# A change to a kernel

A Trainium2 kernel in raw Bass. Each change is traced through the code before it is run; then its result is given, and at the end why.

## The inputs

From the reference program:

~~~python
kernel_name = 'mk_gnn_resnorm_d2_gnn_r8_46cb7a'
~~~

The reference program's inputs, by name, type and shape:

~~~text
x: float32 [6250, 256]
src: int32 [106250]
dst: int32 [106250]
L0_gnn_hyperedge_attr: float32 [1250, 256]
L0_gnn_W: float32 [256, 256]
L0_gnn_att: float32 [1, 8, 64]
L1_gnn_W_gc: float32 [256, 256]
L1_gnn_b_gc: float32 [256]
L1_gnn_W_res: float32 [256, 256]
L1_gnn_b_res: float32 [256]
L1_gnn_Wg: float32 [256, 64]
L1_gnn_bg: float32 [64]
L1_gnn_w1: float32 [64, 256, 512]
L1_gnn_b1: float32 [64, 512]
L1_gnn_w2: float32 [64, 512, 256]
L1_gnn_b2: float32 [64, 256]
L1_gnn_gamma: float32 [256]
L1_gnn_beta: float32 [256]
~~~

## The kernel

This version passes the check below. Parts that the changes do not touch are left out, as marked.

~~~python
from contextlib import ExitStack
import concourse.bass as bass
from concourse import mybir
F32 = mybir.dt.float32
F16 = mybir.dt.float16
BF16 = mybir.dt.bfloat16
I32 = mybir.dt.int32
I16 = mybir.dt.int16
ALU = mybir.AluOpType
ACT = mybir.ActivationFunctionType
X = mybir.AxisListType.X
P = 128
NODES, FEAT = 6250, 256
NTILE = -(-NODES // P)
# ... lines 15 to 22 left out
NT = -(-2 * (EDGES // PAIR + NTILE) // 16) * 16
NTM = 4 * P
HEADS, CH = 8, 32
HYPER = 1250
# ... lines 27 to 29 left out
BANK = 512
# ... lines 31 to 41 left out
        self.eng, self.sem, self.base, self.n = eng, sem, 0, 0
# ... lines 43 to 57 left out
        self.sem, self.total = sem, 0
# ... lines 59 to 89 left out
def phase_rank(nc, k):
    with ExitStack() as ctx:
        sb = lambda n, s, d: ctx.enter_context(nc.sbuf_tensor(n, s, d))
        ps = lambda n, s, d: ctx.enter_context(nc.psum_tensor(n, s, d))
        sem = k.sem
# ... lines 95 to 141 left out
        block = ctx.enter_context(nc.Block())
# ... lines 143 to 146 left out
        def _(sp):
            sp.wait_ge(s_kset, 1)
            for j, e in enumerate((k.src, k.dst)):
                sp.dma_start(key[:, j, 0:EFULL], e[0:P * EFULL].rearrange("(p t) -> p t", t=EFULL)).then_inc(s_keys, 16)
                sp.dma_start(key[0:EREST, j, EFULL:EFULL + 1], e[P * EFULL:EDGES].rearrange("(p t) -> p t", t=1)).then_inc(s_keys, 16)
            sp.wait_ge(s_fillr, 1)
            sp.dma_start(k.SS.rearrange("(p t) c -> p t c", p=P), fill[:, :, :]).then_inc(s_fill, 16)
            sp.wait_ge(s_tabs, 1)
            for j in range(3):
                sp.dma_start(k.tab[j, :].rearrange("(p t) -> p t", p=P), tabi[:, j, :]).then_inc(s_out, 16)
            sp.wait_ge(s_out, stored)
# ... lines 158 to 185 left out
        def _(act):
            act.wait_ge(s_const, 8)
            act.activation(upper16[:, :], k.upper[:, :], ACT.Copy).then_inc(s_u16, 1)
# ... lines 189 to 276 left out
def phase_project(nc, k):
    with ExitStack() as ctx:
        sb = lambda n, s, d: ctx.enter_context(nc.sbuf_tensor(n, s, d))
        ps = lambda n, s, d: ctx.enter_context(nc.psum_tensor(n, s, d))
        sem = k.sem
# ... lines 282 to 284 left out
        xT = sb("xT", [P, 2, 2, P], F32)
# ... lines 286 to 288 left out
        pT = ps("pT", [P, 2, 2, P], F32)
        pX = ps("pX", [P, 2, BANK], F32)
        pC = ps("pC", [P, BANK], F32)
        s_w = sem("w_loaded")
# ... lines 293 to 297 left out
        s_mm = sem("projected")
# ... lines 299 to 303 left out
        idle = k.idle
        block = ctx.enter_context(nc.Block())
        @block.sync
        def _(sp):
# ... lines 308 to 316 left out
            for c in range(HCH):
                t = NTILE + c
                rows = min(P, HYPER - c * P)
# ... lines 320 to 327 left out
        def _(pool):
            scatter = k.sources.on(pool)
            scatter.columns(0, ECOLS)
            scatter.finish()
# ... lines 332 to 355 left out
            def transpose(u, loaded):
                pe.wait_ge(s_x[u], loaded)
                pe.sem_inc(idle["pe"], 1)
                for c in range(2):
                    last = pe.transpose(pT[:, u, c, :], xin[:, u, c * P:(c + 1) * P], k.ident[:, :])
                last.then_inc(s_tr, 1)
# ... lines 362 to 386 left out
        def _(dve):
            o = k.order.on(dve)
            dve.memset(xin[:, :, :], 0.0).then_inc(s_xz, 1)
            dve.wait_ge(s_w, 32)
            def logits(dst, rows, n, half):
                w = attb[:, :, half * CH:(half + 1) * CH].unsqueeze(1).to_broadcast([P, n, HEADS, CH])
                pv = prod[:, 0:n * FEAT].rearrange("p (i h c) -> p i h c", h=HEADS, c=CH)
                o(dve.tensor_tensor(pv, rows.rearrange("p i (h c) -> p i h c", c=CH), w, ALU.mult))
                o(dve.tensor_reduce(dst, pv, X, ALU.add))
            for r in range(NTILE // 7):
                dve.wait_ge(s_cp, 7 * r + 9)
                logits(k.a[:, 7 * r:7 * r + 7, :], k.big1[:, 7 * r:7 * r + 7, :], 7, 0)
            for r in range(2):
                dve.wait_ge(s_cp, NTILE + 5 * r + 7)
                logits(k.bE[:, 5 * r:5 * r + 5, :], eh[:, 5 * r:5 * r + 5, :], 5, 1)
            dve.sem_inc(s_b, 1)
def phase_count(nc, k):
    with ExitStack() as ctx:
        sb = lambda n, s, d: ctx.enter_context(nc.sbuf_tensor(n, s, d))
        sem = k.sem
        Q, U = 4, 4
# ... lines 408 to 417 left out
        s_in, loaded = k.inputs(32)
# ... lines 419 to 421 left out
        s_mm = sem("counted")
# ... lines 423 to 432 left out
        idle = k.idle
        block = ctx.enter_context(nc.Block())
        @block.sync
        def _(sp):
            sp.dma_start(edges[:, :, :], k.SS.rearrange("(p t) c -> p t c", p=P)).then_inc(s_in, 16)
            sp.dma_start(tab[:, :], k.tab[0:1, :]).then_inc(s_in, 16)
            sp.wait_ge(s_z, 7)
            sp.dma_start(k.DS.rearrange("(p t) c -> p t c", p=P), fill[:, :, :]).then_inc(s_fill, 16)
            sp.wait_ge(s_in, loaded)
            with sp.Fori(0, NT // Q) as i:
                for q in range(Q // 2):
                    bucket = sp.value_load(tab[0:1, bass.ds(i * (Q // 2) + q, 1)], min_val=0, max_val=NTILE)
                    sp.wait_ge(s_evac, bucket + 1)
                    sp.sem_inc(s_go, 1)
# ... lines 447 to 470 left out
        def _(dve):
# ... lines 472 to 478 left out
            dve.wait_ge(s_in, loaded)
# ... lines 480 to 489 left out
        def _(pe):
# ... lines 491 to 493 left out
            last.then_inc(s_mm, 1)
            pe.wait_ge(s_mm, 1)
            pe.sem_inc(s_used, U)
            with pe.Fori(0, NT // (U * Q)) as i:
                for u in range(U):
                    n = i * U + u
                    for q in range(Q):
# ... lines 501 to 507 left out
                        last.then_inc(s_mm, 1)
                    pe.wait_ge(s_mm, n * Q + Q + 1)
                    pe.sem_inc(s_used, 1)
        @block.scalar
        def _(act):
            act.sem_inc(s_evac, 1)
            act.wait_ge(s_z, 7)
            act.wait_ge(s_in, loaded)
            def snapshot(b, u):
                ends = act.value_load(k.ends[0:1, bass.ds(b, 1)], min_val=1, max_val=NT)
                act.wait_ge(s_mm, ends + 1)
# ... lines 519 to 521 left out
                act.activation(snap[:, u, :], run[:, 0:HC], ACT.Copy, accum_out=k.degrun[:, bass.ds(b, 1)]).then_inc(s_snap, 1)
                act.wait_ge(s_snap, b + 1)
                act.sem_inc(s_evac, 1)
            def logs(b, u, joined):
                act.wait_ge(s_diff, b + 1)
                act.sem_inc(idle["act"], 1)
                act.activation(lc[:, u, :], lc[:, u, :], ACT.Ln, bias=tiny[:, 0:1]).then_inc(s_ln, 1)
# ... lines 529 to 532 left out
                act.activation(none[:, u, :], lc[:, u, :], ACT.Relu, bias=tiny[:, 1:2], scale=-1e28).then_inc(s_ln, 1)
                act.wait_ge(s_ln, b * 2 + 2)
                act.sem_inc(idle["act"], 1)
                act.activation(lc[:, u, :], lc[:, u, :], ACT.Copy, scale=-1.0).then_inc(s_neg, 1)
                act.wait_ge(s_neg, b + 1)
                act.sem_inc(idle["act"], 1)
                act.dma_start(k.LC[bass.ds(b, 1), :, :].rearrange("a p n -> (a p) n"), lc[:, u, :]).then_inc(s_LC[u], 16)
# ... lines 540 to 555 left out
def phase_softmax(nc, k):
    with ExitStack() as ctx:
        sb = lambda n, s, d: ctx.enter_context(nc.sbuf_tensor(n, s, d))
        ps = lambda n, s, d: ctx.enter_context(nc.psum_tensor(n, s, d))
        sem = k.sem
        HALF = HEADS // 2
# ... lines 562 to 572 left out
        rs = sb("rs", [P, 2, HEADS], F32)
        nt = sb("nt", [P, NTILE, HEADS], F32)
        dinv = sb("dinv", [P, NTILE], F32)
        xs = sb("xs", [P, HEADS, CH], F32)
# ... lines 577 to 591 left out
        idle = k.idle
        block = ctx.enter_context(nc.Block())
        row = lambda t, i: t[:, bass.ds(i, 1), :].rearrange("p a n -> p (a n)")
        @block.sync
        def _(sp):
            sp.dma_start(nb[:, :, :], k.bT[:, 0:HC].partition_broadcast(P)).then_inc(s_b, 16)
            for u in range(2):
                sp.dma_start(lc[:, u, :], k.LC[u, :, :]).then_inc(s_lc[u], 16)
            def load(i, u):
                sp.wait_ge(s_m, i * HEADS + HEADS)
                sp.sem_inc(idle["sp"], 1)
                sp.dma_start(lc[:, u, :], k.LC[bass.ds(i + 2, 1), :, :].rearrange("a p n -> (a p) n")).then_inc(s_lc[u], 16)
            with sp.Fori(0, NTILE // 2 - 1) as i:
                for u in range(2):
                    load(i * 2 + u, u)
            load(NTILE - 3, 0)
        @block.gpsimd
        def _(pool):
            scatter = k.targets.on(pool)
            for h in range(2 * NTILE):
                if h:
                    pool.wait_ge(s_pm, h + 2)
                first = min(EARLY + h * HALVES, ECOLS)
                scatter.columns(first, min(first + HALVES, ECOLS))
            scatter.finish()
        @block.vector
        def _(dve):
# ... lines 619 to 633 left out
            def inverse(i, u, g):
                hs = slice(g * HALF, (g + 1) * HALF)
                dve.wait_ge(s_den, i * 2 + g + 1)
                dve.reciprocal(rs[:, u, hs], den[:, u, hs]).then_inc(s_rs, 1)
            def scale(i, u, g):
                hs = slice(g * HALF, (g + 1) * HALF)
                dve.wait_ge(s_rs, i * 2 + g + 1)
                dve.sem_inc(idle["dve"], 1)
                dve.tensor_tensor(xs[:, hs, :], row(k.big1, i)[:, g * HALF * CH:(g + 1) * HALF * CH].rearrange("p (h c) -> p h c", c=CH),
                                  rs[:, u, hs].unsqueeze(2).to_broadcast([P, HALF, CH]), ALU.mult).then_inc(s_xs, 1)
            def half(i, u, g, before, loaded):
# ... lines 645 to 652 left out
                if g == 0:
                    dve.wait_ge(s_lc[u], loaded)
# ... lines 655 to 686 left out
        def _(act):
# ... lines 688 to 691 left out
            def split(i, u):
                act.activation(ai[:, u, :], row(a2, i), ACT.Copy).then_inc(s_ai, 1)
            def lower(i, u, h, used):
# ... lines 695 to 700 left out
                act.activation(low[:, h % HALF, :], nb[:, h, :], ACT.Identity, bias=ai[:, u, HEADS + h:HEADS + h + 1],
                               scale=0.2).then_inc(s_low, 1)
# ... lines 703 to 707 left out
            def keep(i, u):
# ... lines 709 to 711 left out
                act.activation(row(k.rD, i), rs[:, u, :], ACT.Copy).then_inc(s_kept, 1)
            def half(i, u, g, before, more):
# ... lines 714 to 733 left out
                act.activation(den[:, u, h:h + HALF], asum[:, u, h:h + HALF], ACT.Identity, bias=eps[:, :]).then_inc(s_den, 1)
# ... lines 735 to 766 left out
def phase_messages_back(nc, k):
    with ExitStack() as ctx:
        sb = lambda n, s, d: ctx.enter_context(nc.sbuf_tensor(n, s, d))
        ps = lambda n, s, d: ctx.enter_context(nc.psum_tensor(n, s, d))
        sem = k.sem
        Q, B = 4, 4
        NI = NT // Q
        ROW = FEAT + HEADS
# ... lines 775 to 785 left out
        rows = sb("rowsS", [P, B, Q, ROW], F32)
# ... lines 787 to 792 left out
        s_in, loaded = k.inputs(48)
# ... lines 794 to 810 left out
        s_mm = sem("messages_summed")
        s_add = sem("messages_kept")
        idle = k.idle
        block = ctx.enter_context(nc.Block())
        @block.sync
        def _(sp):
            sp.dma_start(Rl[:, :], k.total[:, 0:HYPER]).then_inc(s_in, 16)
            sp.dma_start(edges[:, :, :], k.SS.rearrange("(p t) c -> p t c", p=P)).then_inc(s_in, 16)
            sp.dma_start(tab[:, :], k.tab[2:3, :]).then_inc(s_in, 16)
            sp.wait_ge(s_oe, HCH // 2 + 1)
            sp.dma_start(k.OEB.rearrange("(c p) n -> p c n", p=P), oeb[:, :, :]).then_inc(s_tb, 16)
        @block.gpsimd
        def _(pool):
            bound = pool.to_reg(HCH * P - 1)
            pool.wait_ge(s_tb, 16)
            pool.wait_ge(s_idx, 1)
            for n in range(NI):
                if n >= B:
                    pool.wait_ge(s_mm, (n - B) * (Q // 2) + Q // 2)
                for q in range(Q):
                    pool.indirect_dma_start(rows[:, n % B, q, :], None, k.OEB[:, :],
                                            bass.IndirectOffsetOnAxis(ap=idx[:, n * Q + q:n * Q + q + 1], axis=0),
                                            bounds_check=bound).then_inc(s_g[n % B], 16)
        @block.tensor
        def _(pe):
            pe.wait_ge(s_in, loaded)
# ... lines 837 to 849 left out
            def transpose(n, u):
                pe.wait_ge(s_oh, n + 1)
                pe.wait_ge(s_Tc, n + 1)
                pe.sem_inc(idle["pe"], 1)
                for q in range(Q):
                    last = pe.transpose(pO[:, u % 2, q, :], oh[:, u % B, q, :], k.ident[:, :])
                last.then_inc(s_T, 1)
# ... lines 857 to 866 left out
            def sums(n, u):
                pe.wait_ge(s_mul, n + 1)
                pe.sem_inc(idle["pe"], 1)
                for q in range(Q):
                    g = q // 2
                    if q % 2 == 0:
                        pe.wait_ge(s_add, n * (Q // 2) + g + 1)
                        pe.sem_inc(idle["pe"], 1)
                    last = pe.matmul(pm[:, (u % 2) * (Q // 2) + g, 0:FEAT], oh[:, u % B, q, :], rows[:, u % B, q, 0:FEAT],
                                     start=(q % 2 == 0), stop=(q % 2 == 1))
                    if q % 2:
                        last.then_inc(s_mm, 1)
# ... lines 879 to 890 left out
            for u in range(B):
                step(NI - B + u, u, B - u)
        @block.scalar
        def _(act):
            act.wait_ge(s_in, loaded)
            for r in range(HCH // 2):
                act.wait_ge(s_tp, r + 1)
                act.activation(oeb[:, 2 * r:2 * r + 2, 0:FEAT], pO[:, r % 2, :, :].rearrange("p (c g) n -> p c (g n)", c=2),
                               ACT.Copy).then_inc(s_oe, 1)
            act.activation(oeb[:, :, FEAT:], k.bE[:, :, :], ACT.Copy).then_inc(s_oe, 1)
            act.sem_inc(s_Tc, 2)
            def buckets(n, u):
                at = [act.value_load(tab[0:1, bass.ds(n * (Q // 2) + q, 1)], min_val=0, max_val=NTILE - 1) for q in range(Q // 2)]
                act.wait_ge(s_U, n + 1)
                act.sem_inc(idle["act"], 1)
                for q in range(Q // 2):
                    act.activation(uq[:, u % 2, q, :, :].rearrange("p s n -> p (s n)"),
                                   u3[:, bass.ds(at[q], 1), :, :].rearrange("p a s n -> p (a s n)"), ACT.Copy).then_inc(s_uq, 1)
            def copy(n, u):
# ... lines 910 to 912 left out
                act.activation(ohT[:, u % 2, :, :], pO[:, u % 2, :, :], ACT.Copy).then_inc(s_Tc, 1)
# ... lines 914 to 929 left out
            with act.Fori(0, NI // B - 1) as i:
                for u in range(B):
                    step(i * B + u, u, B)
            for u in range(B):
                step(NI - B + u, u, B - u)
        @block.vector
        def _(dve):
# ... lines 937 to 946 left out
            dve.memset(k.big1[:, :, :], 0.0).then_inc(s_z, 1)
            dve.wait_ge(s_in, loaded)
            dve.tensor_scalar(idx[:, :], edges[:, :, 1], 0.0, None, ALU.max).then_inc(s_idx, 1)
            dve.wait_ge(s_bc, 1)
            for c, n in banks(0, HYPER):
                o(dve.tensor_scalar(binv[:, c:c + n], pm[:, c // BANK, 0:n], 1.0, None, ALU.max))
# ... lines 953 to 959 left out
            def prepare(n, u):
                dve.tensor_tensor(oh[:, u % B, :, :], k.iota[:, :].unsqueeze(1).to_broadcast([P, Q, P]),
                                  edges[:, bass.ds(n * Q, Q), 0:1].to_broadcast([P, Q, P]), ALU.is_equal).then_inc(s_oh, 1)
            def exponents(n, u, gathered):
                uu = pU[:, u % 2, 0:Q * 2 * HEADS].rearrange("p (q h) -> p q h", q=Q)
                b = rows[:, u % B, :, FEAT:]
# ... lines 966 to 972 left out
            def weigh(n, u):
                r = rows[:, u % B, :, 0:FEAT].rearrange("p q (h c) -> p q h c", c=CH)
                dve.wait_ge(s_e, n + 1)
                dve.tensor_tensor(r, r, w[:, u % 2, :, :].unsqueeze(3).to_broadcast([P, Q, HEADS, CH]), ALU.mult).then_inc(s_mul, 1)
            def buckets(n):
                return [dve.value_load(tab[0:1, bass.ds(n * (Q // 2) + g, 1)], min_val=0, max_val=NTILE - 1) for g in range(Q // 2)]
            def add(n, u, at):
                for g in range(Q // 2):
                    m = k.big1[:, bass.ds(at[g], 1), :].rearrange("p a n -> p (a n)")
# ... lines 982 to 989 left out
            def step(n, u, gathered, more):
                at = buckets(n - 1)
                dve.wait_ge(s_mm, n * (Q // 2))
# ... lines 993 to 999 left out
            def last(n, u, gathered):
                at = buckets(n - 1)
                dve.wait_ge(s_mm, n * (Q // 2))
                dve.sem_inc(idle["dve"], 1)
                if n + 1 < NI:
                    exponents(n + 1, u + 1, gathered)
                add(n - 1, u - 1, at)
                if n + 1 < NI:
                    weigh(n + 1, u + 1)
            with dve.Fori(0, NI // B - 1) as i:
# ... lines 1010 to 1012 left out
                o.leave(NI // B - 1)
            for u in range(1, B + 1):
                last(NI - B + u, u, 16 * Q * (NI // B))
            dve.wait_ge(s_add, NI * (Q // 2) + Q)
def phase_first_norm(nc, k):
    with ExitStack() as ctx:
        sb = lambda n, s, d: ctx.enter_context(nc.sbuf_tensor(n, s, d))
        ps = lambda n, s, d: ctx.enter_context(nc.psum_tensor(n, s, d))
# ... lines 1021 to 1027 stand in the diff
        rstd = sb("rstd", [P, NTILE], F32)
# ... lines 1029 to 1036 stand in the diff
        s_used = sem("xc_used")
        s_dg = sem("degree_ready")
        s_dq = sem("degree_root_ready")
        s_v = sem("variance_ready")
        s_sd = sem("deviation_ready")
        s_n = sem("rows_normalised")
        s_tr = sem("rows_turned")
# ... lines 1044 to 1049 stand in the diff
        rows = lambda t, r, n: t[r * K * P:(r * K + n) * P, :].rearrange("(i p) n -> p i n", p=P)
        @block.sync
        def _(sp):
            def load(r):
                u = r % 2
                if r >= 2:
                    sp.wait_ge(s_used, r - 1)
                full = K if r < NR - 1 else K - 1
                sp.dma_start(xc[:, u, 0:full, :], rows(k.x, r, full)).then_inc(s_x[u], 16)
                if full < K:
                    sp.dma_start(xc[0:LAST, u, full, :], k.x[(NTILE - 1) * P:NODES, :]).then_inc(s_x[u], 16)
# ... lines 1061 to 1068 stand in the diff
            for r in range(NR):
                if r + 2 < NR:
                    load(r + 2)
# ... lines 1072 to 1077 stand in the diff
            pool.tensor_copy(k.idxT[:, :], k.edgesT[:, :, 1]).then_inc(s_gi, 1)
# ... lines 1079 to 1085 stand in the diff
                if t >= 2:
                    pe.wait_ge(s_xT, t - 1)
                for c in range(2):
                    last = pe.transpose(pT[:, u, c * P:(c + 1) * P], k.big1[:, t, c * P:(c + 1) * P], k.ident[:, :])
                last.then_inc(s_tr, 1)
            def multiply(t):
                u = t % 2
# ... lines 1093 to 1100 stand in the diff
                if t + 1 < NTILE:
                    turn(t + 1)
                multiply(t)
        @block.scalar
        def _(act):
            def root(r):
                act.wait_ge(s_v, r + 1)
                act.activation(rstd[:, r * K:(r + 1) * K], rstd[:, r * K:(r + 1) * K], ACT.Sqrt).then_inc(s_sd, 1)
            def copy(t):
                act.wait_ge(s_tr, t + 1)
                if t >= 2:
                    act.wait_ge(s_mm, t - 1)
                act.activation(xT[:, t % 2, :, :].rearrange("p c n -> p (c n)"), pT[:, t % 2, 0:FEAT], ACT.Copy).then_inc(s_xT, 1)
            def scale(t):
                r, c = t // K, t % K
# ... lines 1116 to 1122 stand in the diff
            act.wait_ge(s_dq, 2)
            for t in range(NTILE):
                if t % K == 0 and t // K + 1 < NR:
                    root(t // K + 1)
                copy(t)
                if t:
                    scale(t - 1)
            scale(NTILE - 1)
        @block.vector
        def _(dve):
            o = k.order.on(dve)
            o(dve.tensor_scalar(dsq[:, :], k.deg[:, :], 1.0, None, ALU.max))
            dve.sem_inc(s_dg, 1)
            def statistics(r):
                sl = slice(r * K, (r + 1) * K)
                y = k.big1[:, sl, :]
                yh = y.rearrange("p i (h c) -> p i h c", c=CH)
                o(dve.tensor_tensor(yh, yh, k.rD[:, sl, :].unsqueeze(3).to_broadcast([P, K, HEADS, CH]), ALU.mult))
                dve.wait_ge(s_x[r % 2], 16 * (r // 2 + 1) + (16 if r == NR - 1 else 0))
                o(dve.tensor_tensor(y, y, xc[:, r % 2, :, :], ALU.add))
                dve.sem_inc(s_used, 1)
                for t in range(r * K, (r + 1) * K):
                    last = dve.bn_stats(st[:, t, :], k.big1[:, t, :])
# ... lines 1146 to 1148 left out
                o(last)
                o(dve.tensor_scalar(rstd[:, sl], mv[:, sl, 1], EPS_LN, None, ALU.add))
                dve.sem_inc(s_v, 1)
            def normalise(r):
                sl = slice(r * K, (r + 1) * K)
                dve.wait_ge(s_sd, r + 1)
                o(dve.reciprocal(rstd[:, sl], rstd[:, sl]))
# ... lines 1156 to 1169 stand in the diff
        ps = lambda n, s, d: ctx.enter_context(nc.psum_tensor(n, s, d))
        sem = k.sem
        Q, B = 4, 4
# ... lines 1173 to 1200 stand in the diff
        block = ctx.enter_context(nc.Block())
# ... lines 1202 to 1220 stand in the diff
        @block.gpsimd
        def _(pool):
            bound = pool.to_reg(NTILE * P - 1)
            for n in range(NI):
                if n >= B:
                    pool.wait_ge(s_mm, (n - B) * (Q // 2) + Q // 2)
                for q in range(Q):
                    pool.indirect_dma_start(rows[:, n % B, q, 0:FEAT], None, k.H[:, :],
                                            bass.IndirectOffsetOnAxis(ap=idx[:, n * Q + q:n * Q + q + 1], axis=0),
# ... lines 1230 to 1239 stand in the diff
                pe.wait_ge(s_g[u], i * (16 * Q) + 16 * Q)
                pe.sem_inc(idle["pe"], 1)
                for q in range(Q):
                    g = q // 2
                    if q % 2 == 0:
                        pe.wait_ge(s_add, n * (Q // 2) + g + 1)
                        pe.sem_inc(idle["pe"], 1)
                    last = pe.matmul(pm[:, (u % 2) * (Q // 2) + g, 0:FEAT + 1], oh[:, u, q, :], rows[:, u, q, :],
# ... lines 1248 to 1290 stand in the diff
            dve.memset(rows[:, :, :, FEAT:], 1.0).then_inc(s_m0, 1)
            dve.memset(zero[:, :], 0.0).then_inc(s_z, 1)
            def prepare(n, u):
                dve.tensor_tensor(oh[:, u, :, :], k.iota[:, :].unsqueeze(1).to_broadcast([P, Q, P]),
                                  edges[:, bass.ds(n * Q, Q), 0:1].to_broadcast([P, Q, P]), ALU.is_equal).then_inc(s_oh, 1)
            def add(n, u, more):
                to = [dve.value_load(tab[0:1, bass.ds(n * (Q // 2) + g, 1)], min_val=0, max_val=NTILE - 1) for g in range(Q // 2)]
                dve.wait_ge(s_mm, n * (Q // 2) + Q // 2)
# ... lines 1299 to 1301 left out
                for g in range(Q // 2):
                    m = k.big2[:, bass.ds(to[g], 1), :].rearrange("p a n -> p (a n)")
# ... lines 1304 to 1307 left out
            with dve.Fori(0, NI // B - 1) as i:
                for u in range(B):
                    add(i * B + u, u, True)
            for u in range(B):
                add(NI - B + u, u, False)
def phase_route(nc, k):
    with ExitStack() as ctx:
        sb = lambda n, s, d: ctx.enter_context(nc.sbuf_tensor(n, s, d))
        ps = lambda n, s, d: ctx.enter_context(nc.psum_tensor(n, s, d))
        sem = k.sem
        G, E = 7, EXPERTS
        NR = NTILE // G
# ... lines 1320 to 1348 left out
        p3 = ps("p3", [P, 2, BANK], F32)
        pL = ps("pL", [P, 2, BANK], F32)
        pR = ps("pR", [P, 2, BANK], F32)
        pS = ps("pS", [P, BANK], F32)
        s_w, loaded = k.inputs(32)
# ... lines 1354 to 1372 left out
        block = ctx.enter_context(nc.Block())
        @block.sync
        def _(sp):
            def load(r):
# ... lines 1377 to 1379 left out
                sp.dma_start(rr[:, u, :, :], k.R[r * G * P:(r + 1) * G * P, :].rearrange("(i p) n -> p i n", p=P)).then_inc(s_rr[u], 16)
            load(0)
            sp.dma_start(Wg[:, :, :], k.Wg.rearrange("(c p) n -> p c n", p=P)).then_inc(s_w, 16)
            sp.dma_start(bg[:, :], k.bg.partition_broadcast(P)).then_inc(s_w, 16)
# ... lines 1384 to 1386 left out
            for r in range(2, NR):
# ... lines 1388 to 1392 left out
        def _(pool):
            bound = pool.to_reg(SLOTS - 1)
            pool.iota(tn2[:, :], [[1, 2]], base=0, channel_multiplier=2,
                      allow_small_or_imprecise_dtypes=True).then_inc(s_cst, 1)
            pool.affine_select(out=rowmask[:, :], in_=k.ones[:, 0:1], compare_op=ALU.is_ge, fill=0.0,
                               base=LAST - 1, pattern=[[0, 1]], channel_multiplier=-1).then_inc(s_cst, 1)
            pool.iota(ebase[:, :], [[CAP, E]], base=0, channel_multiplier=0,
                      allow_small_or_imprecise_dtypes=True).then_inc(s_cst, 1)
            for r in range(NR):
                pool.wait_ge(s_idx, r + 1)
                for t in range(r * G, (r + 1) * G):
                    for j in range(2):
                        pool.indirect_dma_start(k.xbuf[:, :], bass.IndirectOffsetOnAxis(ap=sidx[:, t, j:j + 1], axis=0),
                                                k.big2[:, t, 0:FEAT], None, bounds_check=bound,
                                                oob_is_err=False).then_inc(s_sc, 16)
            pool.wait_ge(s_sc, 32 * NTILE)
        @block.tensor
        def _(pe):
            pe.wait_ge(s_w, loaded)
            def turn(t):
# ... lines 1413 to 1416 left out
                for c in range(2):
                    last = pe.transpose(p3[:, u, c * P:(c + 1) * P], k.big2[:, t, c * P:(c + 1) * P], k.ident[:, :])
# ... lines 1419 to 1427 left out
            def ranks(r):
# ... lines 1429 to 1434 left out
                pe.matmul(pR[:, u, 0:G * E], k.ones[:, :], flat(cum[:, u, 0:G, :]), start=False, stop=True).then_inc(s_pr, 1)
# ... lines 1436 to 1446 left out
            pe.matmul(pS[:, 0:E], k.ones[:, :], cum[:, (NR - 1) % 2, G, :], start=True, stop=True).then_inc(s_tot, 1)
        @block.scalar
        def _(act):
            act.wait_ge(s_sq, 1)
            act.activation(din[:, :], din[:, :], ACT.Sqrt).then_inc(s_sq, 1)
            for t in range(NTILE):
                act.wait_ge(s_tr3, t + 1)
                if t >= 2:
                    act.wait_ge(s_lg, t - 1)
                act.activation(x3T[:, t % 2, :, :].rearrange("p c n -> p (c n)"), p3[:, t % 2, 0:2 * P], ACT.Copy).then_inc(s_x3T, 1)
            act.wait_ge(s_dv, 1)
            act.activation(k.gate[:, 1, :], v[:, 1, :], ACT.Exp).then_inc(s_ex, 1)
        @block.vector
        def _(dve):
# ... lines 1461 to 1473 left out
            dve.wait_ge(s_w, loaded)
# ... lines 1475 to 1555 left out
def phase_experts(nc, k):
    with ExitStack() as ctx:
        sb = lambda n, s, d: ctx.enter_context(nc.sbuf_tensor(n, s, d))
        ps = lambda n, s, d: ctx.enter_context(nc.psum_tensor(n, s, d))
        sem = k.sem
        HK = HID // P
        B = 4
# ... lines 1563 to 1572 left out
        xT = sb("xTe", [P, 2, 2, P], F32)
        hT = sb("hT", [P, 2, HK, P], F32)
        y = sb("ye", [P, 2, FEAT], F32)
        pT = ps("pTe", [P, 2, BANK], F32)
        pH = ps("pH", [P, 2, HK, P], F32)
        pY = ps("pY", [P, 2, BANK], F32)
        s_in, loaded = k.inputs(48)
# ... lines 1580 to 1588 left out
        s_h = sem("hidden_summed")
# ... lines 1590 to 1594 left out
        idle = k.idle
        block = ctx.enter_context(nc.Block())
# ... lines 1597 to 1602 left out
        def _(sp):
# ... lines 1604 to 1606 left out
            sp.wait_ge(s_in, loaded)
# ... lines 1608 to 1610 left out
            def load(t, u, i):
# ... lines 1612 to 1614 left out
                sp.sem_inc(idle["sp"], 1)
                sp.dma_start(xt[:, u, :], k.xbuf[bass.ds(at * P, P), :]).then_inc(s_lx[u], 16)
                sp.dma_start(w1[:, u, :, :], k.w1[bass.ds(e, 1), :, :].rearrange("a (c p) n -> p (a c) n", p=P)).then_inc(s_ld[u], 16)
                sp.dma_start(w2[:, u, :, :], k.w2[bass.ds(e, 1), :, :].rearrange("a (c p) n -> p (a c) n", p=P)).then_inc(s_ld[u], 16)
                sp.dma_start(b2[:, u, :], k.b2parts[bass.ds(e, 1), :, :].rearrange("a j n -> (a j) n")).then_inc(s_ld[u], 16)
            tiles(sp, load)
        @block.tensor
        def _(pe):
            pe.wait_ge(s_in, loaded)
# ... lines 1624 to 1628 left out
            pe.sem_inc(s_h, 2)
            pe.wait_ge(s_b, 1)
            def turn(t, w, loaded):
                u = w % 2
                pe.wait_ge(s_lx[w], loaded)
# ... lines 1634 to 1638 left out
            def hidden(t, w, loaded):
                u = w % 2
                pe.wait_ge(s_ld[w], loaded)
# ... lines 1642 to 1648 left out
                last.then_inc(s_h, 1)
# ... lines 1650 to 1674 left out
        def _(act):
            act.wait_ge(s_in, loaded)
            act.sem_inc(s_g, 2)
            act.wait_ge(s_b, 1)
            def body(t, u, i):
                e = act.value_load(tab[0:1, bass.ds(t, 1)], min_val=0, max_val=EXPERTS - 1)
                act.wait_ge(s_h, t + 3)
                act.wait_ge(s_y, t + B - 1)
                act.sem_inc(idle["act"], 1)
                for c in range(HK):
                    last = act.activation(hT[:, u % 2, c, :], pH[:, u % 2, c, :], ACT.Gelu, bias=b1T[:, c, bass.ds(e, 1)])
                last.then_inc(s_g, 1)
            tiles(act, body)
        @block.vector
        def _(dve):
            o = k.order.on(dve)
            dve.memset(ones3[:, :], 1.0).then_inc(s_o3, 1)
            dve.wait_ge(s_in, loaded)
# ... lines 1693 to 1698 left out
            dve.tensor_copy(b1T[:, :, :].rearrange("p c e -> p (c e)"), pT[:, 0, 0:HK * EXPERTS]).then_inc(s_b, 1)
            dve.sem_inc(s_xT, 2)
            dve.sem_inc(s_yc, 2)
            def rows(t, u):
                dve.wait_ge(s_tr, t + 1)
                dve.wait_ge(s_h, t + 1)
                dve.tensor_copy(xT[:, u % 2, :, :].rearrange("p c n -> p (c n)"), pT[:, u % 2, 0:FEAT]).then_inc(s_xT, 1)
# ... lines 1706 to 1720 left out
        def _(pool):
            pool.sem_inc(s_yfree, 2)
            def store(t, u, stored):
                pool.wait_ge(s_yc, t + 3)
                pool.sem_inc(idle["pool"], 1)
                pool.dma_start(k.ybuf[bass.ds(t * P, P), :], y[:, u, :]).then_inc(s_st[u], 16)
                pool.wait_ge(s_st[u], stored)
                pool.sem_inc(s_yfree, 1)
            with pool.Fori(0, MT // 2) as i:
                for u in range(2):
                    store(i * 2 + u, u, i * 16 + 16)
            store(MT - 1, 0, 16 * (MT // 2) + 16)
def phase_last_norm(nc, k):
    with ExitStack() as ctx:
        sb = lambda n, s, d: ctx.enter_context(nc.sbuf_tensor(n, s, d))
        ps = lambda n, s, d: ctx.enter_context(nc.psum_tensor(n, s, d))
        sem = k.sem
        K, B, S = 7, 6, 4
        NR = NTILE // K
        rows = sb("crows", [P, B, 2, FEAT], F32)
# ... lines 1741 to 1745 left out
        scale = sb("scaleL", [P, FEAT], F32)
# ... lines 1747 to 1752 left out
        s_in, loaded = k.inputs(32)
# ... lines 1754 to 1762 left out
        s_r = sem("column_deviation_ready")
# ... lines 1764 to 1770 left out
        block = ctx.enter_context(nc.Block())
        @block.sync
        def _(sp):
            sp.dma_start(gb[:, 0, :], k.gamma.partition_broadcast(P)).then_inc(s_in, 16)
            sp.dma_start(gb[:, 1, :], k.beta.partition_broadcast(P)).then_inc(s_in, 16)
            for r in range(NR):
                sp.wait_ge(s_o, (r + 1) * K)
                full = K if r < NR - 1 else K - 1
                sp.dma_start(k.out[r * K * P:(r * K + full) * P, :].rearrange("(i p) n -> p i n", p=P),
                             k.big1[:, r * K:r * K + full, :]).then_inc(s_out, 16)
            sp.dma_start(k.out[(NTILE - 1) * P:NODES, :], k.big1[0:LAST, NTILE - 1, :]).then_inc(s_out, 16)
            sp.wait_ge(s_out, stored)
        @block.gpsimd
        def _(pool):
            bound = pool.to_reg(MT * P - 1)
            for t in range(NTILE):
                if t >= B:
                    pool.wait_ge(s_add, 2 * (t - B + 1))
                for j in range(2):
                    pool.indirect_dma_start(rows[:, t % B, j, :], None, k.ybuf[:, :],
                                            bass.IndirectOffsetOnAxis(ap=k.gidx[:, t, j:j + 1], axis=0),
                                            bounds_check=bound).then_inc(s_g[t % B], 16)
                if t == 0:
                    pool.affine_select(out=mask[:, :], in_=k.ones[:, :], compare_op=ALU.is_ge, fill=0.0,
                                       base=LAST - 1, pattern=[[0, P]], channel_multiplier=-1).then_inc(s_mask, 1)
            pool.wait_ge(s_off, 1)
            for r in range(NR):
                x = k.big1[:, r * K:(r + 1) * K, :]
                pool.tensor_tensor(x, x, offset[:, :].unsqueeze(1).to_broadcast([P, K, FEAT]), ALU.add).then_inc(s_xo, 1)
        @block.tensor
        def _(pe):
            for t in range(K):
                pe.wait_ge(s_y, t + 1)
                last = pe.matmul(pc[:, 0, 0:FEAT], k.ones[:, :], k.big2[:, t, 0:FEAT], start=(t == 0), stop=(t == K - 1))
            last.then_inc(s_p, 1)
            for t in range(NTILE):
                last_tile = t == NTILE - 1
                if last_tile:
                    pe.wait_ge(s_mask, 1)
                w = mask if last_tile else k.ones
                pe.wait_ge(s_f, t + 1)
                pe.matmul(pc[:, 1, 0:FEAT], w[:, :], k.big2[:, t, 0:FEAT], start=(t == 0), stop=last_tile)
                pe.wait_ge(s_sq, t + 1)
                pe.matmul(pc[:, 2, 0:FEAT], w[:, :], sq[:, t % S, :], start=(t == 0), stop=last_tile).then_inc(s_sum, 1)
        @block.scalar
        def _(act):
# ... lines 1817 to 1822 left out
            act.activation(scale[:, :], scale[:, :], ACT.Sqrt).then_inc(s_r, 1)
# ... lines 1824 to 1827 left out
            for r in range(NR):
# ... lines 1829 to 1831 left out
                for t in range(r * K, (r + 1) * K):
                    act.activation(k.big1[:, t, :], k.big1[:, t, :], ACT.Identity, bias=nmr[:, t:t + 1],
                                   scale=rstd[:, t:t + 1]).then_inc(s_o, 1)
        @block.vector
        def _(dve):
            o = k.order.on(dve)
            dve.wait_ge(s_in, loaded)
            def add(t, sums):
# ... lines 1840 to 1845 left out
                dve.sem_inc(sums, 1)
# ... lines 1847 to 1863 left out
            dve.wait_ge(s_r, 1)
# ... lines 1865 to 1896 left out
def gnn_resnorm_kernel(nc, x, src, dst, attr, W, att, W_gc, b_gc, W_res, b_res, Wg, bg, w1, b1, w2, b2, gamma, beta, out):
    with ExitStack() as ctx:
        k = Ctx()
        k.x, k.src, k.dst, k.attr, k.W, k.att, k.out = x, src, dst, attr, W, att, out
        k.W_gc, k.b_gc, k.W_res, k.b_res, k.Wg, k.bg = W_gc, b_gc, W_res, b_res, Wg, bg
        k.w1, k.b1, k.w2, k.b2, k.gamma, k.beta = w1, b1, w2, b2, gamma, beta
        k.sem = lambda n: ctx.enter_context(nc.semaphore(n))
# ... lines 1904 to 1907 left out
        k.idle = {e: k.sem("idle_" + e) for e in ("pool", "act", "pe", "sp", "dve")}
        k.inputs = Shared(k.sem("inputs_loaded"))
# ... lines 1910 to 1912 left out
        sb = lambda n, s, d: ctx.enter_context(nc.sbuf_tensor(n, s, d))
# ... lines 1914 to 1924 left out
        k.R = k.dram("residual_rows", (NTILE * P, FEAT), F32)
        k.bT = k.dram("b_rows", (HEADS, HCH * P), F32)
        k.ident = sb("ident", [P, P], F32)
        k.upper = sb("upper", [P, P], F32)
        k.ones = sb("ones", [P, P], F32)
# ... lines 1930 to 1936 left out
        k.big1 = sb("big1", [P, NTILE, FEAT], F32)
        lasting, k.sem = k.sem, early_sem
# ... lines 1939 to 1960 left out
        k.sem = lasting
# ... lines 1962 to 1991 left out
~~~

## The check

Each version is built for the chip and then run in the instruction-level simulator with its race detector on. The run must end, and the outputs must be finite and agree with the reference within bounds. A version can fail by a data race, a semaphore race, a deadlock, NaN or inf, wrong values, a read of memory that it has not written, or a refusal by the build. The simulator fills memory that was never written with NaN and refuses most reads of bytes that still belong to an earlier tile.

## Change 1, to the kernel above

~~~diff
--- before.py
+++ after.py
@@ -1021,7 +1021,8 @@
         sem = k.sem
         K = 7
         NR = NTILE // K
-        Wc = sb("W_gc_in", [P, 2, FEAT], F32)
+        Wc = sb("W_both", [P, 2, 2 * FEAT], F32)
+        bias = sb("bias_both", [P, 2, FEAT], F32)
         xc = sb("xc", [P, 2, K, FEAT], F32)
         st = sb("row_stats", [P, NTILE, 6], F32)
         mv = sb("mean_var", [P, NTILE, 2], F32)
@@ -1029,8 +1030,9 @@
         dsq = sb("dsq", [P, NTILE], F32)
         xT = sb("xT1", [P, 2, 2, P], F32)
         hs = sb("h_rows", [P, 2, K, FEAT], F32)
+        rs = sb("res_rows", [P, 2, K, FEAT], F32)
         pT = ps("pT1", [P, 2, BANK], F32)
-        pX = ps("pX1", [P, 2, BANK], F32)
+        pX = ps("pX1", [P, 2, 2, BANK], F32)
         s_w = sem("W_gc_loaded")
         s_e = sem("target_edges_loaded")
         s_x = [sem("xc_loaded0"), sem("xc_loaded1")]
@@ -1044,6 +1046,8 @@
         s_xT = sem("turned_rows_copied")
         s_mm = sem("h_summed")
         s_h = sem("h_ready")
+        s_r = sem("res_ready")
+        s_rst = [sem("res_stored0"), sem("res_stored1")]
         s_st = [sem("h_stored0"), sem("h_stored1")]
         s_gi = sem("gather_prepared")
         block = ctx.enter_context(nc.Block())
@@ -1061,8 +1065,13 @@
             def store(r):
                 sp.wait_ge(s_h, (r + 1) * K)
                 sp.dma_start(rows(k.H, r, K), hs[:, r % 2, :, :]).then_inc(s_st[r % 2], 16)
+                sp.wait_ge(s_r, (r + 1) * K)
+                sp.dma_start(rows(k.R, r, K), rs[:, r % 2, :, :]).then_inc(s_rst[r % 2], 16)
             load(0)
-            sp.dma_start(Wc[:, :, :], k.W_gc.rearrange("(c p) n -> p c n", p=P)).then_inc(s_w, 16)
+            sp.dma_start(Wc[:, :, 0:FEAT], k.W_gc.rearrange("(c p) n -> p c n", p=P)).then_inc(s_w, 16)
+            sp.dma_start(Wc[:, :, FEAT:], k.W_res.rearrange("(c p) n -> p c n", p=P)).then_inc(s_w, 16)
+            sp.dma_start(bias[:, 0, :], k.b_gc.partition_broadcast(P)).then_inc(s_w, 16)
+            sp.dma_start(bias[:, 1, :], k.b_res.partition_broadcast(P)).then_inc(s_w, 16)
             load(1)
             sp.dma_start(k.edgesT[:, :, :], k.DS.rearrange("(p t) c -> p t c", p=P)).then_inc(s_e, 16)
             sp.dma_start(k.tabT[:, :], k.tab[1:2, :]).then_inc(s_e, 16)
@@ -1072,6 +1081,8 @@
                 store(r)
             sp.wait_ge(s_st[0], 16 * ((NR + 1) // 2))
             sp.wait_ge(s_st[1], 16 * (NR // 2))
+            sp.wait_ge(s_rst[0], 16 * ((NR + 1) // 2))
+            sp.wait_ge(s_rst[1], 16 * (NR // 2))
         @block.gpsimd
         def _(pool):
             pool.wait_ge(s_e, 32)
@@ -1079,7 +1090,7 @@
             pool.memset(k.big2[:, :, :], 0.0).then_inc(s_gi, 1)
         @block.tensor
         def _(pe):
-            pe.wait_ge(s_w, 16)
+            pe.wait_ge(s_w, 64)
             def turn(t):
                 u = t % 2
                 pe.wait_ge(s_n, t + 1)
@@ -1093,8 +1104,11 @@
                 pe.wait_ge(s_xT, t + 1)
                 if t >= 2:
                     pe.wait_ge(s_h, t - 1)
-                for c in range(2):
-                    last = pe.matmul(pX[:, u, 0:FEAT], xT[:, u, c, :], Wc[:, c, :], start=(c == 0), stop=(c == 1))
+                    pe.wait_ge(s_r, t - 1)
+                for m in range(2):
+                    for c in range(2):
+                        last = pe.matmul(pX[:, u, m, 0:FEAT], xT[:, u, c, :], Wc[:, c, m * FEAT:(m + 1) * FEAT],
+                                         start=(c == 0), stop=(c == 1))
                 last.then_inc(s_mm, 1)
             turn(0)
             for t in range(NTILE):
@@ -1116,7 +1130,7 @@
                 act.wait_ge(s_mm, t + 1)
                 if r >= 2 and c == 0:
                     act.wait_ge(s_st[r % 2], 16 * (r // 2))
-                act.activation(hs[:, r % 2, c, :], pX[:, t % 2, 0:FEAT], ACT.Copy, scale=dsq[:, t:t + 1]).then_inc(s_h, 1)
+                act.activation(hs[:, r % 2, c, :], pX[:, t % 2, 0, 0:FEAT], ACT.Copy, scale=dsq[:, t:t + 1]).then_inc(s_h, 1)
             act.wait_ge(s_dg, 1)
             act.activation(dsq[:, :], dsq[:, :], ACT.Sqrt).then_inc(s_dq, 1)
             root(0)
@@ -1156,14 +1170,23 @@
                 for t in range(r * K, (r + 1) * K):
                     y = k.big1[:, t, :]
                     dve.tensor_scalar(y, y, mv[:, t, 0:1], rstd[:, t:t + 1], ALU.subtract, ALU.mult).then_inc(s_n, 1)
+            def residual(r):
+                if r >= 2:
+                    dve.wait_ge(s_rst[r % 2], 16 * (r // 2))
+                for t in range(r * K, (r + 1) * K):
+                    dve.wait_ge(s_mm, t + 1)
+                    dve.tensor_tensor(rs[:, r % 2, t - r * K, :], pX[:, t % 2, 1, 0:FEAT], bias[:, 0, :], ALU.add).then_inc(s_r, 1)
             statistics(0)
             dve.wait_ge(s_dq, 1)
             o(dve.reciprocal(dsq[:, :], dsq[:, :]))
             dve.sem_inc(s_dq, 1)
+            dve.wait_ge(s_w, 64)
+            o(dve.tensor_tensor(bias[:, 0, :], bias[:, 0, :], bias[:, 1, :], ALU.add))
             for r in range(NR):
                 if r + 1 < NR:
                     statistics(r + 1)
                 normalise(r)
+                residual(r)
 def phase_gather(nc, k):
     with ExitStack() as ctx:
         sb = lambda n, s, d: ctx.enter_context(nc.sbuf_tensor(n, s, d))
@@ -1173,28 +1196,13 @@
         edges, tab, idx = k.edgesT, k.tabT, k.idxT
         oh = sb("ohT", [P, B, Q, P], F32)
         rows = sb("rows", [P, B, Q, FEAT + 1], F32)
-        Wr = sb("W_res_in", [P, 2, FEAT], F32)
-        bias = sb("bias_rows", [2, FEAT], F32)
-        xs = sb("x_row", [P, FEAT], F32)
-        xT = sb("xTr", [P, 2, P], F32)
-        res = sb("res_rows", [P, FEAT], F32)
         zero = sb("zeroE", [P, ZCOLS], F32)
         pm = ps("pm", [P, 2 * (Q // 2), BANK], F32)
-        pT = ps("pTr", [P, BANK], F32)
-        pX = ps("pXr", [P, BANK], F32)
-        s_w, loaded = k.inputs(48)
         s_m0 = sem("ones_column_set")
         s_oh = sem("oh_ready")
         s_g = [sem("rows_gathered%d" % b) for b in range(B)]
         s_mm = sem("rows_summed")
         s_add = sem("m_added")
-        s_rxs = sem("res_staged")
-        s_rtr = sem("res_turned")
-        s_rxT = sem("res_turned_copied")
-        s_rmm = sem("res_summed")
-        s_rev = sem("res_copied")
-        s_rst = sem("res_landed")
-        s_rfree = sem("res_buffer_free")
         s_z = sem("zeroE_ready")
         s_zf, stored = k.stores(16 * (SLOTS * FEAT // (P * ZCOLS)))
         idle = k.idle
@@ -1202,19 +1210,12 @@
         NI = NT // Q
         @block.sync
         def _(sp):
-            sp.dma_start(Wr[:, :, :], k.W_res.rearrange("(c p) n -> p c n", p=P)).then_inc(s_w, 16)
-            sp.dma_start(bias[0:1, :], k.b_gc.rearrange("(a n) -> a n", a=1)).then_inc(s_w, 16)
-            sp.dma_start(bias[1:2, :], k.b_res.rearrange("(a n) -> a n", a=1)).then_inc(s_w, 16)
-            sp.sem_inc(s_rfree, 1)
             sp.wait_ge(s_z, 1)
             flat = k.xbuf[0:SLOTS, :].rearrange("(p r) n -> p (r n)", p=P)
             with sp.Fori(0, NTILE) as i:
-                sp.wait_ge(s_rev, i + 2)
+                sp.wait_ge(s_mm, i * (B * Q // 2) + 2)
                 sp.sem_inc(idle["sp"], 1)
-                sp.dma_start(k.R[bass.ds(i * P, P), :], res[:, :]).then_inc(s_rst, 16)
                 sp.dma_start(flat[:, bass.ds(i * ZCOLS, ZCOLS)], zero[:, :]).then_inc(s_zf, 16)
-                sp.wait_ge(s_rst, i * 16 + 16)
-                sp.sem_inc(s_rfree, 1)
             for c in range(NTILE, SLOTS * FEAT // (P * ZCOLS)):
                 sp.dma_start(flat[:, c * ZCOLS:(c + 1) * ZCOLS], zero[:, :]).then_inc(s_zf, 16)
             sp.wait_ge(s_zf, stored)
@@ -1230,10 +1231,7 @@
                                             bounds_check=bound).then_inc(s_g[n % B], 16)
         @block.tensor
         def _(pe):
-            pe.wait_ge(s_w, loaded)
             pe.wait_ge(s_m0, 1)
-            pe.sem_inc(s_rmm, 1)
-            pe.sem_inc(s_rtr, 1)
             def sums(i, u):
                 n = i * B + u
                 pe.wait_ge(s_oh, n + 1)
@@ -1248,43 +1246,9 @@
                                      start=(q % 2 == 0), stop=(q % 2 == 1))
                     if q % 2:
                         last.then_inc(s_mm, 1)
-            with pe.Fori(0, NTILE) as i:
-                sums(i, 0)
-                pe.wait_ge(s_rxs, i + 1)
-                pe.wait_ge(s_rxT, i + 1)
-                pe.sem_inc(idle["pe"], 1)
-                for c in range(2):
-                    last = pe.transpose(pT[:, c * P:(c + 1) * P], xs[:, c * P:(c + 1) * P], k.ident[:, :])
-                last.then_inc(s_rtr, 1)
-                sums(i, 1)
-                pe.wait_ge(s_rxT, i + 2)
-                pe.wait_ge(s_rev, i + 1)
-                pe.sem_inc(idle["pe"], 1)
-                pe.matmul(pX[:, 0:FEAT], k.ones[0:2, :], bias[:, :], start=True, stop=False)
-                for c in range(2):
-                    last = pe.matmul(pX[:, 0:FEAT], xT[:, c, :], Wr[:, c, :], start=False, stop=(c == 1))
-                last.then_inc(s_rmm, 1)
-                sums(i, 2)
-                sums(i, 3)
-            with pe.Fori(NTILE, NI // B) as i:
+            with pe.Fori(0, NI // B) as i:
                 for u in range(B):
                     sums(i, u)
-        @block.scalar
-        def _(act):
-            act.sem_inc(s_rxT, 1)
-            act.sem_inc(s_rev, 1)
-            with act.Fori(0, NTILE) as i:
-                act.wait_ge(s_rtr, i + 1)
-                act.sem_inc(idle["act"], 1)
-                act.activation(xs[:, :], k.big1[:, bass.ds(i, 1), :].rearrange("p a n -> p (a n)"), ACT.Copy).then_inc(s_rxs, 1)
-                act.wait_ge(s_rtr, i + 2)
-                act.wait_ge(s_rmm, i + 1)
-                act.sem_inc(idle["act"], 1)
-                act.activation(xT[:, :, :].rearrange("p c n -> p (c n)"), pT[:, 0:FEAT], ACT.Copy).then_inc(s_rxT, 1)
-                act.wait_ge(s_rmm, i + 2)
-                act.wait_ge(s_rfree, i + 1)
-                act.sem_inc(idle["act"], 1)
-                act.activation(res[:, :], pX[:, 0:FEAT], ACT.Copy).then_inc(s_rev, 1)
         @block.vector
         def _(dve):
             dve.sem_inc(s_add, Q)
~~~

### Trace

1. Hunks in order.
 - phase_first_norm tiles: `Wc` becomes `[P, 2, 2 * FEAT]`; `bias` `[P, 2, FEAT]` and `rs` `[P, 2, K, FEAT]` are new; `pX` becomes `[P, 2, 2, BANK]`.
 - New semaphores `s_r` and `s_rst[0..1]`.
 - Sync: `store` also sends `rs` to `k.R`; four loads on `s_w`; two end waits on `s_rst`.
 - Tensor: start wait 64; `multiply` runs two groups and also waits on `s_r`.
 - Scalar: `scale` reads `pX[:, t % 2, 0, ...]`.
 - Vector: new `residual(r)`, the bias sum, and a call after `normalise(r)`.
 - phase_gather: residual tiles, `k.inputs(48)`, the residual semaphores and the whole scalar block are removed; the sync loop waits on `s_mm`; the PE loop is merged into `pe.Fori(0, NI // B)`.

2. PSUM room. `pT` is 2 x 512 fp32, 2 banks. `pX` is 2 x 2 x 512 fp32, 4 banks. The sum is 6 of 8 banks. Each matmul writes 256 fp32 columns, within one bank, and m=0 and m=1 lie in different banks. The Trainium skill says a start matmul clears bits only in the bank it writes, so the two groups do not disturb each other.

3. SBUF growth. `Wc` adds 2048 bytes per partition, `bias` 2048, `rs` 2*7*256*4 = 14336: 18432 bytes in all. `big1` is 49*256*4 = 50176 bytes, but many persistent sizes are in left-out lines, so a total cannot be formed.

4. Weight and bias loads. Four DMAs add 16 each to `s_w`, 64 in total. PE waits for 64, and the vector engine waits for 64 before reading `bias`. Since only the full total is awaited, partial completions of several DMAs cannot satisfy it early. The DMA slices of `Wc` are `0:256` and `256:512`, each `[P, 2, 256]`, which matches `"(c p) n -> p c n"`. Both weights have FEAT columns by the matmul slices, so the reads `m * FEAT:(m + 1) * FEAT` land on written bytes.

5. Is the bias sum visible to `residual`? It is wrapped in `o(...)`, the ordering helper that the surrounding same-engine dependences use, for example `o(dve.reciprocal(dsq...))`. The helper's body is left out. In its output `bias[:, 0, :]` overlaps the first input exactly, an elementwise in-place add.

6. Operands of the new add: `pX[:, t % 2, 1, 0:FEAT]` is one PSUM input and `bias` one SBUF input, output SBUF fp32. Only one input is from PSUM, which the Trainium skill permits for VectorE.

7. Bank conflicts. For tile t PE writes banks (u,0) and (u,1); ACT reads (u,0) after `s_mm` t+1, the vector engine reads (u,1) after `dve.wait_ge(s_mm, t + 1)`. `last.then_inc(s_mm, 1)` sits on the last of four matmuls, and matmuls complete in program order, so both groups are finished. PE reuses slot u at t=2 after `s_h >= 1` and `s_r >= 1`: tile 0 read by both engines. At t=9 it needs 8 and 8, tile 7's reads. The scalar and vector readers are on different banks.

8. `rs` slots. Round 2 waits `s_rst[0] >= 16`, round 3 `s_rst[1] >= 16`, round 6 `s_rst[0] >= 48`. Stores 0, 2, 4 make 48 on slot 0. NTILE = ceil(6250/128) = 49, NR = 7, so the end waits are 64 and 48, with stores 0,2,4,6 and 1,3,5. The counts agree.

9. Can the vector engine and PE wait on each other? The vector order is now `statistics(r + 1)`, `normalise(r)`, `residual(r)`, then the next r. `residual(r)` waits `s_mm` up to 7r+7, so it needs `multiply(7r+6)`. On PE the loop is `if t + 1 < NTILE: turn(t + 1)` and then `multiply(t)`, and `turn(t)` begins with `pe.wait_ge(s_n, t + 1)`.

10. First round by hand. `statistics(0)`, bias sum, `statistics(1)`, `normalise(0)`: `s_n` reaches 7, one per tile. PE: turn(0) needs 1; t=0: turn(1) needs 2, multiply(0) gives `s_mm`=1; and so on to t=5: turn(6) needs 7, which holds, then multiply(5) gives `s_mm`=6. The vector engine in `residual(0)` passes tiles 0 to 5 with `s_mm` >= 1..6, and `s_r` becomes 6.

11. t=6 on PE: 7 < 49, so `turn(7)` is issued first and waits `s_n >= 8`. The only printed increment of `s_n` is the `tensor_scalar` of `normalise`, and the eighth belongs to `normalise(1)`. On the vector queue that follows `residual(0)`, whose last tile waits `s_mm >= 7`. That seventh increment is from `multiply(6)`, behind `turn(7)` on PE. Each engine processes its waits in stream order, so neither moves.

12. Could another engine release it? Scalar: `copy(6)` needs `s_tr >= 7`, given by turn(6); `scale(5)` needs `s_mm >= 6`. At t=7 it meets `root(2)`, waiting `s_v >= 3`, which comes from `statistics(2)`, also after `residual(0)`. Scalar increments neither `s_n` nor `s_mm`. Sync waits on `s_h`, 7 for `store(0)`, and stops at 6. The left-out lines 1146 to 1148 lie inside `statistics` between `bn_stats` and `o(last)`, before the point of the stall. The loop closes.

13. Before the change no vector wait named `s_mm` in this phase, so `normalise(1)` ran ahead freely and PE's one-tile lookahead was harmless.

14. phase_gather, briefly. The removed scalar block carried only residual work: `xs`, `xT`, `res`. Its waits on `s_rtr`, `s_rmm` and `s_rfree` go with their producers. The sync loop waits `s_mm >= 8i+2`, at i=48 386, reached as long as NI // B exceeds 48, which the old `Fori(NTILE, NI // B)` implies. `k.R` is now written in the earlier phase, with completion awaited there. Nothing here is reached in time to matter.

15. Weighing. The stall at tile 6 is certain on every schedule, since it depends only on program order on the two queues. The unformable SBUF total leaves a small chance of a build refusal first, and no unordered access appears in the first round. The forecast is a deadlock between the vector engine's `residual(0)` waiting `s_mm >= 7` and PE's `turn(7)` waiting `s_n >= 8`.

Verdict before the run: it deadlocks (chance of passing: 2 in 100).

### Result

The version deadlocked.

~~~text
DeadlockException: Deadlock detected!
simulate(): machine quiescent with 8 timeline(s) still parked — deadlock:
  Core 0: DVE waits for PE, PE waits for DVE.
  The program has branches, so an instruction said to be still to come may never run.
  Core 0: DVE is stuck at I-9115 (TensorTensor, kernel.py:1178): h_summed (Sem120) is 6 and must be >= 7. PE I-8304 (Matmult, kernel.py:1110) would add 1, but comes 7 instructions after I-8295, where PE is stuck; 42 more instructions would add to it.
  Core 0: PE is stuck at I-8295 (EventSemaphore, just before kernel.py:1100): rows_normalised (Sem117) is 7 and must be >= 8. DVE I-9144 (TensorScalarPtr, kernel.py:1172) would add 1, but comes 22 instructions after I-9115, where DVE is stuck; 41 more instructions would add to it.
  Core 0: PL is stuck at I-9404 (EventSemaphore, just after kernel.py:1090): barrier_Pool_Activation_PE_DVE_SP_gather (Sem96) is 0 and must be >= 4. ACT I-9395 (Drain, just after kernel.py:1133) would add 1, but comes 138 instructions after I-8804, where ACT is stuck; 19 more instructions would add to it.
  Core 0: SP is stuck at I-8182 (DMACopy, kernel.py:1067): h_ready (Sem121) is 6 and must be >= 7. ACT I-8809 (Activation, kernel.py:1133) would add 1, but comes 3 instructions after I-8804, where ACT is stuck; 42 more instructions would add to it.
  Core 0: ACT is stuck at I-8804 (Activation, kernel.py:1122): variance_ready (Sem115) is 2 and must be >= 3. DVE I-9140 (EventSemaphore, just be
~~~

## Trying a fix

Step 11 found it: DVE I-9115 is the `residual(0)` wait, `h_summed` 6 short of 7, and PE I-8295 is the `turn(7)` wait, `rows_normalised` 7 short of 8. `residual(r)` must therefore follow `normalise(r + 1)`, while its own waits stay.

~~~diff
--- before.py
+++ after.py
@@ -1187,5 +1187,7 @@
                     statistics(r + 1)
                 normalise(r)
-                residual(r)
+                if r:
+                    residual(r - 1)
+            residual(NR - 1)
 def phase_gather(nc, k):
     with ExitStack() as ctx:
~~~

Before `residual(r - 1)` asks for `s_mm` 7r, `normalise(r)` has raised `s_n` to 7r + 7, so `turn(7r)` passes. `statistics(3)` needs `load(3)`, behind `store(0)`, whose `s_r` 7 comes from `residual(0)`, issued earlier; later rounds repeat this. The last residual has no lookahead turn before it. Slots keep their `s_rst` and `s_r` waits, and no space is added. The remaining risk is a fault in the gather phase, which has not yet run. Chance of passing: 88 in 100.

The patched version passed the check.

The pass confirms the reordering and, in the same run, the merged gather phase; the patched version was not run on a chip. The patch cures the fault and keeps the change whole. "must therefore follow `normalise(r + 1)`" is too strong: the last add of `residual(r)` needs only the first tile of `normalise(r + 1)` before it, or `multiply` ahead of `turn` on PE at the round's edge. It gives up the early drain of `pX`.

## Why change 1 failed

The deciding rule, from the code and the message, is that each queue meets its waits in program order, so an increment that stands behind a parked wait cannot come before that wait is met; here each of the two waits needs an increment that stands behind the other. Before the change, `normalise(r + 1)` could wait for PE's sums only through other engines, by `root` on the scalar queue and by `load` behind `store` on the sync queue. In the printed lines those were sums of rounds before r, never the last sum of round r, which kept the lookahead safe. The Trainium skill lists unsatisfiable semaphore waits as a cause of hangs, so a chip would likely hang too (not run).

The trace in hindsight. The forecast before the run was right. Steps 9 to 12 decided it, and they hold. The recounts hold too: 18432 bytes of growth, 6 banks, 64 and 48 at the end waits, 386 for the last trip of the gather phase's sync loop.

Step 3 left the SBUF total open; the runs show that the build accepted it. Step 5 rested on the left-out body of `o`, and step 13's "no vector wait named `s_mm`" on the left-out lines inside `statistics`. Step 13's reason is also thin beyond `normalise(1)`: the vector queue can wait for a sum through another engine without naming `s_mm`, as `normalise(2)` does through `root(2)`, which stands behind `scale(5)`. The stall came before the gather phase, so the first run left step 14 untested; the patched version ran through that phase and passed.

To carry over. When a consumer of an engine's results is put on the queue that also feeds that engine, write out both queues at the round boundary: a one-tile lookahead such as `turn(t + 1)` before `multiply(t)` can need the next round's input before it delivers this round's last result.
